# A change to a kernel

A Trainium2 kernel in Tile for eight cores. Each change is traced through the code before it is run; then its result is given, and at the end why.

## The inputs

From the reference program:

~~~python
kernel_name = 'mk_seq_preln_d1_jaxref_r2_cea20f'
~~~

The reference program's inputs, by name, type and shape, before any split over the cores:

~~~text
L0_attn_x: bfloat16 [4, 2048, 512]
L0_attn_ocr_context: bfloat16 [4, 1024, 512]
L0_attn_Wq: bfloat16 [512, 512]
L0_attn_bq: bfloat16 [512]
L0_attn_Wk: bfloat16 [512, 512]
L0_attn_bk: bfloat16 [512]
L0_attn_Wv: bfloat16 [512, 512]
L0_attn_bv: bfloat16 [512]
L0_attn_Wo: bfloat16 [512, 512]
L0_attn_bo: bfloat16 [512]
L0_attn_ocr_bias: bfloat16 [512]
L0_ffn_weight: bfloat16 [512, 512]
L0_ffn_bias: bfloat16 [512]
~~~

## The kernel

This version passes the check below.

~~~python
import math
from collections import deque
from contextlib import ExitStack
import ml_dtypes
import numpy as np
import concourse.bass as bass
from concourse import mybir
BF = mybir.dt.bfloat16
F32 = mybir.dt.float32
I32 = mybir.dt.int32
AF = mybir.ActivationFunctionType
ALU = mybir.AluOpType
AX = mybir.AxisListType
PSUM = bass.MemoryType.PSUM
D = 512
SCALE = 1.0 / math.sqrt(32.0)
BAND = 0.1
EPS = 1e-5
SAFE = (60.0 / SCALE) ** 2
def input_shard_spec():
    return {}
def _band_table():
    m = np.ones((128, 132), np.float32)
    for k in range(128):
        m[k, k:k + 5] = math.exp(BAND)
    return m.astype(ml_dtypes.bfloat16)
def _select_table():
    m = np.zeros((128, 32), np.float32)
    for f in range(128):
        m[f, 8 * (f // 32):8 * (f // 32) + 8] = 1.0
    return m.astype(ml_dtypes.bfloat16)
def _shift_table():
    m = np.zeros((128, 132), np.float32)
    for q in range(128):
        m[q, q:q + 5] = BAND / SCALE
    return m
def _edge_table():
    t = np.ones((8, 128, 4), np.float32)
    e = math.exp(BAND)
    for r in range(8):
        if r % 2 == 0:
            t[r, 0, 0] = t[r, 0, 1] = t[r, 1, 1] = e
        else:
            t[r, 126, 2] = t[r, 127, 2] = t[r, 127, 3] = e
    return t.reshape(1024, 4).astype(ml_dtypes.bfloat16)
def kernel(tc, ins, outs):
    nc = tc.nc
    out = outs[0][:].flatten_outer_dims()
    xf = ins["L0_attn_x"][:].flatten_outer_dims()
    pid = nc.partition_id()
    other = (pid // 2) * 2048 + (1 - pid % 2) * 1024
    ident_d = nc.inline_tensor(np.eye(128, dtype=ml_dtypes.bfloat16), name="ident_c")
    band_d = nc.inline_tensor(_band_table(), name="band_c")
    edge_d = nc.inline_tensor(_edge_table(), name="edge_c")
    sel_d = nc.inline_tensor(_select_table(), name="sel_c")
    shift_d = nc.inline_tensor(_shift_table(), name="shift_c")
    ENG = mybir.EngineType
    outer = ExitStack()
    cp = outer.enter_context(tc.tile_pool(name="const", bufs=1))
    big = outer.enter_context(tc.tile_pool(name="big", bufs=1))
    with ExitStack() as st:
        wk = st.enter_context(tc.tile_pool(name="work", bufs=2))
        ep = st.enter_context(tc.tile_pool(name="exp", bufs=5))
        gp = st.enter_context(tc.tile_pool(name="gather", bufs=2))
        sps = st.enter_context(tc.tile_pool(name="sps", bufs=3, space=PSUM))
        ops = st.enter_context(tc.tile_pool(name="ops", bufs=1, space=PSUM))
        mps = st.enter_context(tc.tile_pool(name="mps", bufs=1, space=PSUM))
        xt = {}
        def load_x(t, eng):
            x_t = big.tile([128, 2, D], BF, name=f"x{t}")
            off = pid * 1024 + t * 128 if t < 8 else other + (t - 8) * 128
            eng.dma_start(out=x_t[:], in_=xf[bass.ds(off, 256), :].rearrange("(j p) f -> p j f", p=128))
            xt[t], xt[t + 1] = x_t[:, 0, :], x_t[:, 1, :]
        wrow = {}
        def load_w(nm, a, eng):
            w = wk.tile([128, D], BF, name="wraw", bufs=4)
            src = ins["L0_ffn_weight" if nm == "f" else f"L0_attn_W{nm}"]
            eng.dma_start(out=w[:], in_=src[a * 128:(a + 1) * 128, :])
            wrow[nm, a] = w
        def col(nm, key):
            b = cp.tile([128, 4], BF, name=nm)
            nc.scalar.dma_start(out=b[:], in_=ins[key][:].rearrange("(g p) -> p g", p=128))
            return b
        def rowb(nm, key):
            b = cp.tile([128, D], BF, name=nm)
            nc.sync.dma_start(out=b[:], in_=ins[key][:].partition_broadcast(128))
            return b
        WT = {nm: big.tile([128, 4, D], BF, name=f"WT{nm}") for nm in "kqvof"}
        hT = big.tile([128, 4, 2048], BF, name="hT")
        KT = big.tile([128, 4, 2048], BF, name="KT")
        QT = big.tile([128, 4, 1024], BF, name="QT")
        V = big.tile([128, 16, D], BF, name="V")
        OT = big.tile([128, 4, 1024], BF, name="OT")
        acc = [big.tile([128, 2, 256], F32, name=f"acc{c}") for c in range(4)]
        ident = cp.tile([128, 128], BF, name="ident")
        band = cp.tile([128, 132], BF, name="band")
        edge = cp.tile([128, 4], BF, name="edge")
        load_x(0, nc.sync)
        nc.scalar.dma_start(out=ident[:], in_=ident_d[:, :])
        for nm in "kqv":
            load_w(nm, 0, nc.scalar)
        bk = col("bk", "L0_attn_bk")
        bq = col("bq", "L0_attn_bq")
        ob = col("ob", "L0_attn_ocr_bias")
        load_x(2, nc.sync)
        sel = cp.tile([128, 32], BF, name="sel")
        nc.scalar.dma_start(out=sel[:], in_=sel_d[:, :])
        bv = rowb("bv", "L0_attn_bv")
        nc.sync.dma_start(out=band[:], in_=band_d[:, :])
        nc.sync.dma_start(out=edge[:], in_=edge_d[bass.ds(pid * 128, 128), :])
        for t in range(4, 16, 2):
            load_x(t, nc.sync)
        bo = rowb("bo", "L0_attn_bo")
        fb = rowb("fb", "L0_ffn_bias")
        for nm in "qkvo":
            lo = 0 if nm == "o" else 128
            for i in range(4):
                nc.sync.dma_start_transpose(out=WT[nm][:, i, lo:], in_=ins[f"L0_attn_W{nm}"][lo:, i * 128:(i + 1) * 128])
        for a in range(4):
            load_w("f", a, nc.sync)
        zero = cp.tile([128, D], BF, name="zero")
        nc.vector.memset(zero[:], 0.0)
        ones = cp.tile([128, 32], BF, name="ones")
        nc.vector.memset(ones[:], 1.0)
        mhalf = cp.tile([128, 2], F32, name="mhalf")
        nc.vector.memset(mhalf[:], -0.5)
        bqf = cp.tile([128, 4], F32, name="bqf")
        bkf = cp.tile([128, 4], F32, name="bkf")
        def misc(shape, dt, pro=False):
            if pro:
                return sps.tile(shape, dt, name="pm", tag="S")
            return mps.tile(shape, dt, name="mm", tag="m")
        def copy(dst, src, eng):
            (nc.scalar.copy if eng == "a" else nc.vector.tensor_copy)(dst, src)
        def transpose4(src, dst, eng="v", pro=False):
            ps = misc([128, 4, 128], BF, pro)
            for i in range(4):
                nc.tensor.transpose(ps[:, i, :], src[:, i * 128:(i + 1) * 128], ident[:])
            copy(dst, ps[:], eng)
        def wt_block(nm, a, eng="v", src=None, pro=False):
            transpose4(wrow[nm, a] if src is None else src, WT[nm][:, :, a * 128:(a + 1) * 128], eng, pro)
        def stats(srcs, tag):
            n = len(srcs)
            mv = wk.tile([128, n, 2], F32, name="mv" + tag, bufs=3)
            for j, src in enumerate(srcs):
                s6 = wk.tile([128, 6], F32, name="s6" + tag, bufs=3)
                nc.vector.bn_stats(s6[:], src)
                nc.vector.bn_aggr(mv[:, j, :], s6[:])
            rs = wk.tile([128, n], F32, name="rs" + tag, bufs=3)
            nc.gpsimd.tensor_scalar(rs[:], mv[:, :, 1], EPS, None, op0=ALU.add)
            nc.gpsimd.tensor_tensor(rs[:], rs[:], mhalf[:, :n], op=ALU.pow)
            return mv, rs
        hs = {}
        lnst = {}
        def lns(p):
            lnst[p] = stats([xt[2 * p], xt[2 * p + 1]], "a")
        def lns1(p):
            lns(p)
        def lnh(p):
            mv, rs = lnst.pop(p)
            h = wk.tile([128, 2, D], BF, name="h", bufs=3)
            for j in range(2):
                nc.vector.tensor_scalar(h[:, j, :], xt[2 * p + j], mv[:, j, 0:1], rs[:, j:j + 1], op0=ALU.subtract, op1=ALU.mult)
            hs[p] = h
        def lnT(p, eng="v"):
            h = hs.pop(p)
            ps = misc([128, 4, 256], BF, True)
            for j in range(2):
                for i in range(4):
                    nc.tensor.transpose(ps[:, i, j * 128:(j + 1) * 128], h[:, j, i * 128:(i + 1) * 128], ident[:])
            copy(hT[:, :, p * 256:(p + 1) * 256], ps[:], eng)
        cur = {}
        def mm4(ps, lhsT, rhs, start, stop):
            for j in range(4):
                nc.tensor.matmul(ps[32 * j:32 * j + 32], lhsT[:, 32 * j:32 * j + 32], rhs, start=start, stop=stop,
                                 skip_group_check=True)
        def mm_T(ps, nm, g, lo, n, rng=range(4)):
            for i in rng:
                mm4(ps, WT[nm][:, i, g * 128:(g + 1) * 128], hT[:, i, lo:lo + n], i == 0, i == 3)
        def evac_T(ps, nm, g, lo, n, eng="v"):
            dst, bias = (QT, bqf) if nm == "q" else (KT, bkf)
            if eng == "a":
                nc.scalar.activation(dst[:, g, lo:lo + n], ps, AF.Identity, bias=bias[:, g:g + 1])
            else:
                nc.vector.tensor_scalar(dst[:, g, lo:lo + n], ps, bias[:, g:g + 1], None, op0=ALU.add)
        def mm_V(ps, g, tiles):
            for j, t in enumerate(tiles):
                for i in range(4):
                    mm4(ps[:, j, :], hT[:, i, t * 128:(t + 1) * 128], WT["v"][:, i, g * 128:(g + 1) * 128], i == 0, i == 3)
        def evac_V(ps, g, t0, n):
            nc.vector.tensor_tensor(V[:, t0:t0 + n, g * 128:(g + 1) * 128], ps,
                                    bv[:, g * 128:(g + 1) * 128].unsqueeze(1).to_broadcast([128, n, 128]), op=ALU.add)
        def proj_T(nm, g, lo, n, part):
            if part == 0:
                cur[nm] = misc([128, 512], F32)
            mm_T(cur[nm][:], nm, g, lo, n, (0, 1) if part == 0 else (2, 3))
            if part:
                evac_T(cur[nm][:], nm, g, lo, n)
        def proj_V(g, t0, n, part):
            if part == 0:
                cur["v"] = misc([128, 4, 128], F32)
            mm_V(cur["v"][:, 2 * part:2 * part + 2], g, range(t0 + 2 * part, t0 + 2 * part + 2))
            if part:
                evac_V(cur["v"][:], g, t0, n)
        def kq(p, ea="v", eb="v"):
            ps = misc([128, 2, 256], F32)
            for j, nm in enumerate("kq"):
                mm_T(ps[:, j, :], nm, 0, p * 256, 256)
            evac_T(ps[:, 0, :], "k", 0, p * 256, 256, ea)
            evac_T(ps[:, 1, :], "q", 0, p * 256, 256, eb)
        def vp(p):
            ps = misc([128, 2, 128], F32)
            mm_V(ps, 0, [2 * p, 2 * p + 1])
            evac_V(ps[:], 0, 2 * p, 2)
        def kp_(p):
            ps = misc([128, 256], F32)
            mm_T(ps[:], "k", 0, p * 256, 256)
            evac_T(ps[:], "k", 0, p * 256, 256)
        units = []
        done = {}
        def visit(g, q0, qn, kts, mode=""):
            nk = 512 // qn
            for i in range(0, len(kts), nk):
                units.append((g, q0, qn, kts[i:i + nk], i == 0, i + nk >= len(kts), mode))
        def kpairs(a, b):
            return list(range(2 * a, 2 * b))
        visit(0, 0, 256, kpairs(0, 2), "A")
        visit(0, 256, 256, kpairs(0, 3), "A")
        visit(0, 512, 256, kpairs(0, 4), "A")
        visit(0, 768, 256, kpairs(0, 4), "A")
        visit(0, 0, 256, kpairs(2, 8), "B")
        visit(0, 256, 256, kpairs(3, 8), "B")
        visit(0, 512, 256, kpairs(4, 8), "B")
        visit(0, 768, 256, kpairs(4, 8), "B")
        ALL = list(range(16))
        for c, g in [(0, 1), (1, 1), (2, 1), (0, 2), (1, 2), (0, 3), (1, 3), (2, 2), (2, 3)]:
            visit(g, c * 256, 256, ALL)
            if g == 3:
                done[len(units) - 1] = [2 * c, 2 * c + 1]
        for t in (6, 7):
            for g in (1, 2, 3):
                visit(g, t * 128, 128, ALL)
            done[len(units) - 1] = [t]
        NU = len(units)
        Es, Ss = {}, {}
        def qk(u):
            g, q0, qn, kts = units[u][:4]
            for hp in range(2):
                S = sps.tile([128, 2, len(kts), qn], F32, name="S", tag="S")
                Ss[u, hp] = S
            for k, kt in enumerate(kts):
                for hh in range(4):
                    nc.tensor.matmul(Ss[u, hh // 2][:, hh % 2, k, :], KT[32 * hh:32 * hh + 32, g, kt * 128:(kt + 1) * 128],
                                     QT[32 * hh:32 * hh + 32, g, q0:q0 + qn], start=True, stop=True)
        def exps(u):
            E = ep.tile([128, 4, len(units[u][3]), units[u][2]], BF, name="E", tag="E")
            Es[u] = E
            for hp in range(2):
                nc.scalar.activation(E[:, hp * 2:hp * 2 + 2], Ss.pop((u, hp))[:], AF.Exp, scale=SCALE)
        def bands(u):
            g, q0, qn, kts = units[u][:4]
            E = Es[u]
            for k, kt in enumerate(kts):
                lo, hi = max(kt * 128 - 2, q0), min(kt * 128 + 130, q0 + qn)
                todo = []
                if kt < 8 and lo < hi:
                    o = lo - (kt * 128 - 2)
                    todo.append((lo - q0, hi - q0, band[:, o:o + hi - lo]))
                if kt == 8 and q0 + qn == 1024:
                    todo.append((qn - 2, qn, edge[:, 0:2]))
                if kt == 15 and q0 == 0:
                    todo.append((0, 2, edge[:, 2:4]))
                for a, b, m in todo:
                    sl = E[:, :, k, a:b]
                    nc.vector.tensor_tensor(sl, sl, m.unsqueeze(1).to_broadcast([128, 4, b - a]), op=ALU.mult)
                    debt[0] += 0.06 + (b - a) * 0.0022
        def pv(u):
            g, q0, qn, kts, first, last, mode = units[u]
            E = Es.pop(u)
            if first:
                cur["o"] = ops.tile([128, 2, 256], F32, name="O")
            O = cur["o"]
            for k, kt in enumerate(kts):
                end = last and k == len(kts) - 1
                for hh in range(4):
                    nc.tensor.matmul(O[32 * hh:32 * hh + 32, 0, 0:qn], V[:, kt, g * 128 + hh * 32:g * 128 + hh * 32 + 32],
                                     E[:, hh, k, :], start=(first and k == 0), stop=end, skip_group_check=True)
                for hh in range(4):
                    nc.tensor.matmul(O[32 * hh:32 * hh + 32, 1, 0:qn], ones[:], E[:, hh, k, :],
                                     start=False, stop=end, skip_group_check=True)
        debt = [0.0]
        dq = deque()
        def fin(u, tail=False):
            g, q0, qn, kts, first, last, mode = units[u]
            if not last:
                return
            O = cur["o"]
            debt[0] += 0.65
            if mode == "A":
                nc.vector.tensor_copy(acc[q0 // 256][:], O[:])
                return
            if mode == "B":
                od = acc[q0 // 256]
                nc.vector.tensor_tensor(od[:], od[:], O[:], op=ALU.add)
            else:
                od = wk.tile([128, 2, 256], F32, name="od")
                nc.vector.tensor_copy(od[:, :, :qn], O[:, :, :qn])
            for q in range(0, qn, 128):
                dq.append(lambda q=q: nc.vector.reciprocal(od[:, 1, q:q + 128], od[:, 1, q:q + 128]))
            eng = nc.vector if tail else nc.gpsimd
            dq.append(lambda: eng.tensor_tensor(OT[:, g, q0:q0 + qn], od[:, 0, :qn], od[:, 1, :qn], op=ALU.mult))
        def quant(src, dst, tag, eng=None):
            peng = eng or nc.gpsimd
            s3 = src.rearrange("p (b k) -> p b k", k=32)
            am = wk.tile([128, 16], F32, name="am" + tag)
            sc = wk.tile([128, 16], F32, name="sc" + tag)
            y = wk.tile([128, 16, 32], F32, name="y" + tag)
            m = wk.tile([128, 16, 32], F32, name="m" + tag)
            inv = wk.tile([128, 16], F32, name="inv" + tag)
            nc.vector.tensor_reduce(am[:], s3, axis=AX.X, op=ALU.max, apply_absolute_value=True)
            nc.vector.tensor_scalar(sc[:], am[:], 1.0 / 7.5, 1e-30, op0=ALU.mult, op1=ALU.max)
            nc.vector.reciprocal(inv[:], sc[:])
            peng.tensor_tensor(y[:], s3, inv[:].unsqueeze(2).to_broadcast([128, 16, 32]), op=ALU.mult)
            yield
            nc.vector.tensor_scalar(m[:].bitcast(I32), y[:].bitcast(I32), 0x7F800000, None, op0=ALU.bitwise_and)
            nc.vector.tensor_scalar(m[:], m[:], 1.0, 1.5 * 2.0 ** 20, op0=ALU.max, op1=ALU.mult)
            yield
            nc.vector.tensor_tensor(y[:], y[:], m[:], op=ALU.add)
            nc.vector.tensor_tensor(y[:], y[:], m[:], op=ALU.subtract)
            peng.tensor_tensor(dst.rearrange("p (b k) -> p b k", k=32), y[:],
                               sc[:].unsqueeze(2).to_broadcast([128, 16, 32]), op=ALU.mult)
            yield
        ov = out.rearrange("(r t p) f -> p r t f", r=8, p=128)
        flags = {}
        def send(t, mine):
            w = D + 2 if t == FLAG_T else D
            every = gp.tile([128, 8, w], BF, name=f"every{w}", bufs=1 if w > D else 2)
            with tc.collective(replica_groups=[list(range(8))], shared_outs=[every[:]], sems=1) as cc:
                (recv,) = cc.sems
                inc = cc.remote_dma_broadcast_einops(every[:], mine[:], remote_sem=recv, repeat="R p f -> S p R f")
                cc.wait_inc(recv, inc, acquire=[every[:]])
            nc.sync.dma_start(out=ov[:, :, t, :], in_=every[:, :, 0:D])
            if w > D:
                flags["every"] = every
        gm = cp.tile([128, 6], F32, name="gm")
        def guard_pieces():
            out_ = []
            cur_sq = {}
            def sq(j):
                cur_sq[j] = hT[:, :, (j % 4) * 512:(j % 4 + 1) * 512]
                src = KT[:, :, j * 512:(j + 1) * 512] if j < 4 else QT[:, :, (j - 4) * 512:(j - 3) * 512]
                nc.vector.tensor_tensor(cur_sq[j], src, src, op=ALU.mult)
            def norm(j):
                ps = misc([128, 512], F32)
                for g in range(4):
                    nc.tensor.matmul(ps[32 * g:32 * g + 32], sel[:], cur_sq[j][:, g, :], start=True, stop=True,
                                     skip_group_check=True)
                nc.vector.tensor_reduce(gm[:, j:j + 1], ps[:], axis=AX.X, op=ALU.max)
                debt[0] += 0.3
            def flag():
                mx = cp.tile([128, 2], F32, name="gmx")
                nc.vector.tensor_reduce(mx[:, 0:1], gm[:, 0:4], axis=AX.X, op=ALU.max)
                nc.vector.tensor_reduce(mx[:, 1:2], gm[:, 4:6], axis=AX.X, op=ALU.max)
                nc.vector.tensor_tensor(mx[:, 0:1], mx[:, 0:1], mx[:, 1:2], op=ALU.mult)
                fl = cp.tile([128, 2], F32, name="gfl")
                nc.vector.tensor_scalar(fl[:, 0:1], mx[:, 0:1], SAFE, -1.0, op0=ALU.is_le, op1=ALU.mult)
                nc.vector.tensor_scalar(fl[:, 1:2], fl[:, 0:1], 1.0, None, op0=ALU.add)
                flags["own"] = fl
            for j in range(6):
                out_.append((1.1, lambda j=j: sq(j)))
                if j:
                    out_.append(("P", lambda j=j: norm(j - 1)))
            out_.append(("P", lambda: norm(5)))
            out_.append((0.4, flag))
            return deque(out_)
        def ffn(t, pro=False):
            s = {}
            def a0():
                s["A"] = misc([128, 512], F32, pro)
                s["xb"] = wk.tile([128, D], F32, name="xb")
                nc.gpsimd.tensor_tensor(s["xb"][:], xt[t], bo[:], op=ALU.add)
                for g in range(2):
                    mm4(s["A"], OT[:, g, t * 128:(t + 1) * 128], WT["o"][:, g, :], g == 0, False)
            def a1():
                for g in range(2, 4):
                    mm4(s["A"], OT[:, g, t * 128:(t + 1) * 128], WT["o"][:, g, :], False, g == 3)
                x1 = wk.tile([128, D], F32, name="x1")
                nc.vector.tensor_tensor(x1[:], s["A"][:], s["xb"][:], op=ALU.add)
                s["mv"], s["rs"] = stats([x1[:]], "f")
                s["x1"] = x1
            def d0():
                s["x1b"] = wk.tile([128, D], F32, name="x1b")
                nc.gpsimd.tensor_tensor(s["x1b"][:], s["x1"][:], fb[:], op=ALU.add)
                s["h2"] = wk.tile([128, D], F32, name="h2")
                nc.vector.tensor_scalar(s["h2"][:], s["x1"][:], s["mv"][:, 0, 0:1], s["rs"][:, 0:1], op0=ALU.subtract, op1=ALU.mult)
                s["xd"] = wk.tile([128, D], BF, name="xd")
                s["q"] = quant(s["h2"][:], s["xd"][:], "f", nc.vector if pro else None)
                next(s["q"])
            def tr():
                s["xdT"] = wk.tile([128, 4, 128], BF, name="xdT")
                transpose4(s["xd"], s["xdT"][:], "v", pro)
            def f0():
                s["F"] = misc([128, 512], F32, pro)
                for i in range(2):
                    mm4(s["F"], s["xdT"][:, i, :], WT["f"][:, i, :], i == 0, False)
            def f1():
                for i in range(2, 4):
                    mm4(s["F"], s["xdT"][:, i, :], WT["f"][:, i, :], False, i == 3)
                w = D + 2 if t == FLAG_T else D
                mine = gp.tile([128, w], BF, name=f"mine{w}", bufs=1 if w > D else 2)
                nc.vector.tensor_tensor(mine[:, 0:D], s["F"][:], s["x1b"][:], op=ALU.add)
                if w > D:
                    nc.vector.tensor_copy(mine[:, D:w], flags["own"][:, 1:2].to_broadcast([128, 2]))
                send(t, mine)
            nq = lambda: next(s["q"])
            return deque([("A", a0), ("B", a1), (1.45, d0), (0.75, nq), (1.3, nq), ("P", tr), ("A", f0), ("B", f1)])
        def wf_block(a):
            s = {}
            def q0():
                s["wd"] = wk.tile([128, D], BF, name="wd", bufs=4)
                s["q"] = quant(wrow["f", a][:], s["wd"][:], "f")
                next(s["q"])
            nq = lambda: next(s["q"])
            return [(1.0, q0), (0.75, nq), (1.3, nq)], ("P", lambda: wt_block("f", a, src=s["wd"]))
        first_use = {}
        for u, (g, q0, qn, kts, *_r) in enumerate(units):
            first_use.setdefault((g, "c", q0 // 512), u)
            for kt in kts:
                first_use.setdefault((g, "k", kt // 4), u)
        def proj_pieces(g):
            out_ = []
            def add(dl, fn, *args):
                out_.append((dl, "A", lambda: fn(*args, 0)))
                out_.append((dl, "B", lambda: fn(*args, 1)))
            for b in range(2):
                add(first_use[g, "c", b] - 2, proj_T, "q", g, b * 512, 512)
            for b in range(4):
                add(first_use[g, "k", b] - 2, proj_T, "k", g, b * 512, 512)
                add(first_use[g, "k", b], proj_V, g, b * 4, 4)
            return out_
        early = {
            0: [(vp, 1), (lnT, 2), (lns1, 3)], 1: [(kq, 2), (lnh, 3)], 2: [(vp, 2), (lnT, 3), (lns1, 4)], 3: [(kq, 3), (lnh, 4)],
            4: [(vp, 3), (lns1, 5)], 5: [(lnT, 4), (lnh, 5)], 6: [(kp_, 4), (lns1, 6)], 7: [(vp, 4)], 8: [(lnT, 5), (lnh, 6)],
            9: [(kp_, 5), (lns1, 7)], 10: [(vp, 5)], 11: [(lnT, 6), (lnh, 7)], 12: [(kp_, 6)], 13: [(vp, 6)], 14: [(lnT, 7)],
            15: [(kp_, 7)], 16: [(vp, 7)],
        }
        T_MAIN = 17
        FLAG_T = 5
        with tc.manual_schedule(engines={ENG.PE, ENG.Activation, ENG.DVE, ENG.Pool}):
            warm = misc([128, 512], F32)
            def heat(n):
                for _ in range(n):
                    nc.tensor.matmul(warm[:], zero[:, :128], zero[:], start=True, stop=True, skip_group_check=True)
            heat(10)
            lns(0)
            lns(1)
            wt_block("k", 0, "a", pro=True)
            wt_block("q", 0, "a", pro=True)
            nc.gpsimd.tensor_copy(bkf[:], bk[:])
            nc.gpsimd.tensor_tensor(bqf[:], bq[:], ob[:], op=ALU.add)
            heat(6)
            lnh(0)
            lnT(0)
            heat(3)
            lnh(1)
            wt_block("v", 0, "a", pro=True)
            kq(0, "a", "v")
            lnT(1)
            qk(0)
            vp(0)
            lns(2)
            kq(1, "a", "a")
            lnh(2)
            mp = sorted((p for g in (1, 2, 3) for p in proj_pieces(g)), key=lambda p: p[0])
            due = deque(p[0] for p in mp)
            main = deque(p[1:] for p in mp)
            wfq = deque()
            for a in range(4):
                d_, p_ = wf_block(a)
                wfq.extend(d_)
                main.append(p_)
            guard = guard_pieces()
            lists = [main, wfq, guard]
            lock = None
            def step(u, kinds):
                nonlocal lock
                pe = 0
                for L in list(lists):
                    if not L:
                        lists.remove(L)
                        continue
                    if L is wfq and u < 24 or L is guard and main:
                        continue
                    kind, fn = L[0]
                    if isinstance(kind, float) != (kinds == "d") or any(L is x for x in stepped):
                        continue
                    if kinds == "d":
                        if debt[0] < 1.2:
                            debt[0] += kind
                            L.popleft()
                            stepped.append(L)
                            fn()
                        continue
                    if pe or (lock is not None and lock is not L):
                        continue
                    pe = 1
                    debt[0] += (0.65 if L is main else 1.3) if kind == "B" else 0.35 if kind == "P" else 0
                    L.popleft()
                    stepped.append(L)
                    fn()
                    lock = L if kind == "A" else None
            start_at = {}
            for u in range(NU):
                stepped = []
                debt[0] = max(0.0, debt[0] - 1.81)
                exps(u)
                if u + 1 < NU:
                    qk(u + 1)
                if u > 1:
                    pv(u - 2)
                    fin(u - 2)
                    if u - 2 in done:
                        start_at[u + 1 + units[u - 2][2] // 128] = done[u - 2]
                if u > 0:
                    bands(u - 1)
                if dq:
                    dq.popleft()()
                    debt[0] += 0.87
                if u in start_at:
                    lists.extend(ffn(t) for t in start_at[u])
                for fn, p in early.get(u, ()):
                    fn(p)
                if u >= T_MAIN:
                    step(u, "d")
                    step(u, "p")
                    while len(due) > len(main):
                        due.popleft()
                    while due and due[0] <= u and len(due) <= len(main):
                        due.popleft()
                        kind, fn = main.popleft()
                        fn()
                        lock = main if kind == "A" else None
            bands(NU - 1)
            pv(NU - 2)
            fin(NU - 2)
            pv(NU - 1)
            fin(NU - 1, True)
            while dq:
                dq.popleft()()
            while lists:
                debt[0] = 0
                stepped = []
                step(999, "d")
                step(999, "p")
            for kind, fn in ffn(7, True):
                fn()
            anyf = wk.tile([128, 1], F32, name="anyf")
            nc.vector.tensor_reduce(anyf[:], flags["every"][:, :, D], axis=AX.X, op=ALU.max)
            anyb = wk.tile([128, 1], BF, name="anyb")
            nc.vector.tensor_copy(anyb[:], anyf[:])
            fps = misc([128, 512], F32, True)
            nc.tensor.matmul(fps[0:32, 0:1], ones[:], anyb[:], start=True, stop=True)
            flag_i = cp.tile([1, 1], I32, name="flag_i")
            nc.vector.tensor_copy(flag_i[:], fps[0:1, 0:1])
    unsafe = nc.values_load(flag_i[0:1, 0:1], min_val=0, max_val=128)
    with tc.If(unsafe > 0):
        _exact(tc, out, xf, cp, dict(WT=WT, KT=KT, V=V, hT=hT, ident=ident, bq=bqf, bk=bkf, bv=bv, bo=bo, fb=fb, mhalf=mhalf),
               shift_d)
    outer.close()
def _quant_block(nc, wk, src, dst):
    s3 = src.rearrange("p (b k) -> p b k", k=32)
    am = wk.tile([128, 16], F32, name="am")
    sc = wk.tile([128, 16], F32, name="sc")
    inv = wk.tile([128, 16], F32, name="inv")
    y = wk.tile([128, 16, 32], F32, name="y")
    m = wk.tile([128, 16, 32], F32, name="m")
    nc.vector.tensor_reduce(am[:], s3, axis=AX.X, op=ALU.max, apply_absolute_value=True)
    nc.vector.tensor_scalar(sc[:], am[:], 1.0 / 7.5, 1e-30, op0=ALU.mult, op1=ALU.max)
    nc.vector.reciprocal(inv[:], sc[:])
    nc.vector.tensor_tensor(y[:], s3, inv[:].unsqueeze(2).to_broadcast([128, 16, 32]), op=ALU.mult)
    nc.vector.tensor_scalar(m[:].bitcast(I32), y[:].bitcast(I32), 0x7F800000, None, op0=ALU.bitwise_and)
    nc.vector.tensor_scalar(m[:], m[:], 1.0, 1.5 * 2.0 ** 20, op0=ALU.max, op1=ALU.mult)
    nc.vector.tensor_tensor(y[:], y[:], m[:], op=ALU.add)
    nc.vector.tensor_tensor(y[:], y[:], m[:], op=ALU.subtract)
    nc.vector.tensor_tensor(dst.rearrange("p (b k) -> p b k", k=32), y[:],
                            sc[:].unsqueeze(2).to_broadcast([128, 16, 32]), op=ALU.mult)
def _exact(tc, out, xf, cp, T, shift_d):
    nc = tc.nc
    WT, KT, V, hT, ident = T["WT"], T["KT"], T["V"], T["hT"], T["ident"]
    with ExitStack() as st:
        c1 = st.enter_context(tc.tile_pool(name="xconst", bufs=1))
        wk = st.enter_context(tc.tile_pool(name="xwork", bufs=1))
        ps = st.enter_context(tc.tile_pool(name="xps", bufs=2, space=PSUM))
        shift = c1.tile([128, 132], F32, name="shift")
        nc.sync.dma_start(out=shift[:], in_=shift_d[:, :])
        S = c1.tile([128, 2056], F32, name="Sx")
        nc.vector.memset(S[:], 0.0)
        def norm(src, dst):
            s6 = wk.tile([128, 6], F32, name="s6")
            mv = wk.tile([128, 2], F32, name="mv")
            rs = wk.tile([128, 1], F32, name="rs")
            nc.vector.bn_stats(s6[:], src)
            nc.vector.bn_aggr(mv[:], s6[:])
            nc.gpsimd.tensor_scalar(rs[:], mv[:, 1:2], EPS, None, op0=ALU.add)
            nc.gpsimd.tensor_tensor(rs[:], rs[:], T["mhalf"][:, 0:1], op=ALU.pow)
            nc.vector.tensor_scalar(dst, src, mv[:, 0:1], rs[:], op0=ALU.subtract, op1=ALU.mult)
        def transpose(src, dst, n):
            p = ps.tile([128, 4, 128], BF, name="tp")
            for i in range(n):
                nc.tensor.transpose(p[:, i, :], src[:, i * 128:(i + 1) * 128], ident[:])
            nc.vector.tensor_copy(dst, p[:, 0:n, :])
        with tc.For_i(0, 8192, 2048) as b0:
            for t in range(16):
                x = wk.tile([128, D], BF, name="x", bufs=2)
                nc.sync.dma_start(out=x[:], in_=xf[bass.ds(b0 + t * 128, 128), :])
                h = wk.tile([128, D], BF, name="h")
                norm(x[:], h[:])
                transpose(h, hT[:, :, t * 128:(t + 1) * 128], 4)
            for g in range(4):
                for b in range(4):
                    p = ps.tile([128, 512], F32, name="p")
                    for i in range(4):
                        nc.tensor.matmul(p[:], WT["k"][:, i, g * 128:(g + 1) * 128], hT[:, i, b * 512:(b + 1) * 512],
                                         start=(i == 0), stop=(i == 3))
                    nc.vector.tensor_scalar(KT[:, g, b * 512:(b + 1) * 512], p[:], T["bk"][:, g:g + 1], None, op0=ALU.add)
            for t in range(16):
                p = ps.tile([128, 512], F32, name="p")
                for i in range(4):
                    nc.tensor.matmul(p[:], hT[:, i, t * 128:(t + 1) * 128], WT["v"][:, i, :], start=(i == 0), stop=(i == 3))
                nc.vector.tensor_tensor(V[:, t, :], p[:], T["bv"][:], op=ALU.add)
            with tc.For_i(0, 2048, 128) as q0:
                qt = wk.tile([128, 4, 128], BF, name="qt")
                hq = wk.tile([128, 4, 128], BF, name="hq")
                nc.vector.tensor_copy(hq[:], hT[:, :, bass.ds(q0, 128)])
                for g in range(4):
                    p = ps.tile([128, 512], F32, name="p")
                    for i in range(4):
                        nc.tensor.matmul(p[:, 0:128], WT["q"][:, i, g * 128:(g + 1) * 128], hq[:, i, :],
                                         start=(i == 0), stop=(i == 3))
                    nc.vector.tensor_scalar(qt[:, g, :], p[:, 0:128], T["bq"][:, g:g + 1], None, op0=ALU.add)
                O = wk.tile([128, D], BF, name="O")
                for hd in range(16):
                    g, r = hd // 4, 32 * (hd % 4)
                    for b in range(4):
                        p = ps.tile([128, 512], F32, name="p")
                        nc.tensor.matmul(p[:], qt[r:r + 32, g, :], KT[r:r + 32, g, b * 512:(b + 1) * 512], start=True, stop=True)
                        nc.vector.tensor_copy(S[:, 4 + b * 512:4 + (b + 1) * 512], p[:])
                    diag = S[:, bass.ds(q0 + 2, 132)]
                    nc.vector.tensor_tensor(diag, diag, shift[:], op=ALU.add)
                    mx = wk.tile([128, 1], F32, name="mx")
                    nc.vector.tensor_reduce(mx[:], S[:, 4:2052], axis=AX.X, op=ALU.max)
                    nc.vector.tensor_scalar(mx[:], mx[:], -SCALE, None, op0=ALU.mult)
                    P = wk.tile([128, 2048], BF, name="P")
                    den = wk.tile([128, 1], F32, name="den")
                    nc.scalar.activation(P[:], S[:, 4:2052], AF.Exp, bias=mx[:], scale=SCALE, accum_out=den[:])
                    nc.vector.reciprocal(den[:], den[:])
                    PT = wk.tile([128, 16, 128], BF, name="PT")
                    for b in range(4):
                        transpose(P[:, b * 512:(b + 1) * 512], PT[:, b * 4:(b + 1) * 4, :], 4)
                    p = ps.tile([128, 512], F32, name="p")
                    for t in range(16):
                        nc.tensor.matmul(p[:, 0:32], PT[:, t, :], V[:, t, hd * 32:(hd + 1) * 32], start=(t == 0), stop=(t == 15))
                    nc.vector.tensor_scalar(O[:, hd * 32:(hd + 1) * 32], p[:, 0:32], den[:], None, op0=ALU.mult)
                OTt = wk.tile([128, 4, 128], BF, name="OTt")
                transpose(O, OTt[:], 4)
                A = ps.tile([128, 512], F32, name="p")
                for g in range(4):
                    nc.tensor.matmul(A[:], OTt[:, g, :], WT["o"][:, g, :], start=(g == 0), stop=(g == 3))
                x = wk.tile([128, D], BF, name="xq")
                nc.sync.dma_start(out=x[:], in_=xf[bass.ds(b0 + q0, 128), :])
                x1 = wk.tile([128, D], F32, name="x1")
                nc.vector.tensor_tensor(x1[:], A[:], T["bo"][:], op=ALU.add)
                nc.vector.tensor_tensor(x1[:], x1[:], x[:], op=ALU.add)
                h2 = wk.tile([128, D], F32, name="h2")
                norm(x1[:], h2[:])
                xd = wk.tile([128, D], BF, name="xd")
                _quant_block(nc, wk, h2[:], xd[:])
                xdT = wk.tile([128, 4, 128], BF, name="xdT")
                transpose(xd, xdT[:], 4)
                F = ps.tile([128, 512], F32, name="p")
                for i in range(4):
                    nc.tensor.matmul(F[:], xdT[:, i, :], WT["f"][:, i, :], start=(i == 0), stop=(i == 3))
                nc.vector.tensor_tensor(x1[:], x1[:], T["fb"][:], op=ALU.add)
                y = wk.tile([128, D], BF, name="yo")
                nc.vector.tensor_tensor(y[:], F[:], x1[:], op=ALU.add)
                nc.sync.dma_start(out=out[bass.ds(b0 + q0, 128), :], in_=y[:])
~~~

## The check

Each version is built for the chip and then run in the instruction-level simulator with its race detector on. The run must end, and the outputs must be finite and agree with the reference within bounds. A version can fail by a data race, a semaphore race, a deadlock, NaN or inf, wrong values, a read of memory that it has not written, or a refusal by the build. The simulator fills memory that was never written with NaN and refuses most reads of bytes that still belong to an earlier tile. Tile gives a tile its slot at its first write; tiles of one tag take their slots in the order in which the code first writes them, while other ready work may be reordered; a deadlock over slots is found when the kernel is built.

## Change 1, to the kernel above

~~~diff
--- before.py
+++ after.py
@@ -91,7 +91,8 @@
         QT = big.tile([128, 4, 1024], BF, name="QT")
         V = big.tile([128, 16, D], BF, name="V")
         OT = big.tile([128, 4, 1024], BF, name="OT")
-        acc = [big.tile([128, 2, 256], F32, name=f"acc{c}") for c in range(4)]
+        acc_all = big.tile([128, 4, 2, 256], F32, name="acc")
+        acc = [acc_all[:, c] for c in range(4)]
         ident = cp.tile([128, 128], BF, name="ident")
         band = cp.tile([128, 132], BF, name="band")
         edge = cp.tile([128, 4], BF, name="edge")
@@ -122,6 +123,8 @@
         nc.vector.memset(zero[:], 0.0)
         ones = cp.tile([128, 32], BF, name="ones")
         nc.vector.memset(ones[:], 1.0)
+        gflag = cp.tile([128, 2], F32, name="gflag")
+        nc.vector.memset(gflag[:], 0.0)
         mhalf = cp.tile([128, 2], F32, name="mhalf")
         nc.vector.memset(mhalf[:], -0.5)
         bqf = cp.tile([128, 4], F32, name="bqf")
@@ -297,11 +300,11 @@
             O = cur["o"]
             debt[0] += 0.65
             if mode == "A":
-                nc.vector.tensor_copy(acc[q0 // 256][:], O[:])
+                nc.vector.tensor_copy(acc[q0 // 256], O[:])
                 return
             if mode == "B":
                 od = acc[q0 // 256]
-                nc.vector.tensor_tensor(od[:], od[:], O[:], op=ALU.add)
+                nc.vector.tensor_tensor(od, od, O[:], op=ALU.add)
             else:
                 od = wk.tile([128, 2, 256], F32, name="od")
                 nc.vector.tensor_copy(od[:, :, :qn], O[:, :, :qn])
@@ -323,7 +326,7 @@
             peng.tensor_tensor(y[:], s3, inv[:].unsqueeze(2).to_broadcast([128, 16, 32]), op=ALU.mult)
             yield
             nc.vector.tensor_scalar(m[:].bitcast(I32), y[:].bitcast(I32), 0x7F800000, None, op0=ALU.bitwise_and)
-            nc.vector.tensor_scalar(m[:], m[:], 1.0, 1.5 * 2.0 ** 20, op0=ALU.max, op1=ALU.mult)
+            peng.tensor_scalar(m[:], m[:], 1.0, 1.5 * 2.0 ** 20, op0=ALU.max, op1=ALU.mult)
             yield
             nc.vector.tensor_tensor(y[:], y[:], m[:], op=ALU.add)
             nc.vector.tensor_tensor(y[:], y[:], m[:], op=ALU.subtract)
@@ -342,52 +345,58 @@
             nc.sync.dma_start(out=ov[:, :, t, :], in_=every[:, :, 0:D])
             if w > D:
                 flags["every"] = every
-        gm = cp.tile([128, 6], F32, name="gm")
-        def guard_pieces():
-            out_ = []
-            cur_sq = {}
-            def sq(j):
-                cur_sq[j] = hT[:, :, (j % 4) * 512:(j % 4 + 1) * 512]
-                src = KT[:, :, j * 512:(j + 1) * 512] if j < 4 else QT[:, :, (j - 4) * 512:(j - 3) * 512]
-                nc.vector.tensor_tensor(cur_sq[j], src, src, op=ALU.mult)
-            def norm(j):
-                ps = misc([128, 512], F32)
-                for g in range(4):
-                    nc.tensor.matmul(ps[32 * g:32 * g + 32], sel[:], cur_sq[j][:, g, :], start=True, stop=True,
-                                     skip_group_check=True)
-                nc.vector.tensor_reduce(gm[:, j:j + 1], ps[:], axis=AX.X, op=ALU.max)
-                debt[0] += 0.3
-            def flag():
-                mx = cp.tile([128, 2], F32, name="gmx")
-                nc.vector.tensor_reduce(mx[:, 0:1], gm[:, 0:4], axis=AX.X, op=ALU.max)
-                nc.vector.tensor_reduce(mx[:, 1:2], gm[:, 4:6], axis=AX.X, op=ALU.max)
-                nc.vector.tensor_tensor(mx[:, 0:1], mx[:, 0:1], mx[:, 1:2], op=ALU.mult)
-                fl = cp.tile([128, 2], F32, name="gfl")
-                nc.vector.tensor_scalar(fl[:, 0:1], mx[:, 0:1], SAFE, -1.0, op0=ALU.is_le, op1=ALU.mult)
-                nc.vector.tensor_scalar(fl[:, 1:2], fl[:, 0:1], 1.0, None, op0=ALU.add)
-                flags["own"] = fl
-            for j in range(6):
-                out_.append((1.1, lambda j=j: sq(j)))
-                if j:
-                    out_.append(("P", lambda j=j: norm(j - 1)))
-            out_.append(("P", lambda: norm(5)))
-            out_.append((0.4, flag))
-            return deque(out_)
+        gmk = cp.tile([128, 4], F32, name="gmk")
+        gmq = cp.tile([128, 4], F32, name="gmq")
+        sq = acc_all[:].rearrange("p a b c -> p (a b c)").bitcast(BF)
+        def guard_pieces(g):
+            def sqk():
+                nc.gpsimd.tensor_tensor(sq[:, 0:2048], KT[:, g, :], KT[:, g, :], op=ALU.mult)
+            def sqq():
+                nc.gpsimd.tensor_tensor(sq[:, 2048:3072], QT[:, g, :], QT[:, g, :], op=ALU.mult)
+            def norms(lo, n, dst):
+                ps = misc([128, 512], F32, True)
+                for j in range(n):
+                    nc.tensor.matmul(ps[32 * j:32 * j + 32], sel[:], sq[:, lo + j * 512:lo + (j + 1) * 512], start=True,
+                                     stop=True, skip_group_check=True)
+                nc.vector.tensor_reduce(dst[0:32 * n, g:g + 1], ps[0:32 * n], axis=AX.X, op=ALU.max)
+            return deque([(0.0, sqk), (0.0, sqq), ("wait", None), ("wait", None), ("X", lambda: norms(0, 4, gmk)), ("wait", None),
+                          ("X", lambda: norms(2048, 2, gmq))])
+        def guard_flag():
+            nrm = []
+            for i, (gsrc, n) in enumerate(((gmk, 128), (gmq, 64))):
+                gb = wk.tile([128, 4], BF, name="gb")
+                nc.vector.tensor_copy(gb[:n], gsrc[:n])
+                gt = misc([4, 128], BF, True)
+                nc.tensor.transpose(gt[:, :n], gb[:n], ident[:n, :n])
+                mx = cp.tile([4, 32], F32, name=f"gmx{i}")
+                nc.vector.tensor_reduce(mx[:], gt[:, :n].rearrange("p (b m) -> p m b", m=32), axis=AX.X, op=ALU.max)
+                nrm.append(mx)
+            ok = cp.tile([4, 32], F32, name="gok")
+            nc.vector.tensor_tensor(ok[:], nrm[0][:], nrm[1][:], op=ALU.mult)
+            nc.vector.tensor_scalar(ok[:], ok[:], SAFE, None, op0=ALU.is_le)
+            low = cp.tile([4, 1], F32, name="glow")
+            nc.vector.tensor_reduce(low[:], ok[:], axis=AX.X, op=ALU.min)
+            nc.vector.tensor_scalar(gflag[0:4, :], low[:].to_broadcast([4, 2]), -1.0, 1.0, op0=ALU.mult, op1=ALU.add)
         def ffn(t, pro=False):
             s = {}
-            def a0():
-                s["A"] = misc([128, 512], F32, pro)
+            def xb():
                 s["xb"] = wk.tile([128, D], F32, name="xb")
                 nc.gpsimd.tensor_tensor(s["xb"][:], xt[t], bo[:], op=ALU.add)
-                for g in range(2):
-                    mm4(s["A"], OT[:, g, t * 128:(t + 1) * 128], WT["o"][:, g, :], g == 0, False)
+            def wo(lo, hi):
+                if lo == 0:
+                    s["A"] = misc([128, 512], F32, pro)
+                for g in range(lo, hi):
+                    mm4(s["A"], OT[:, g, t * 128:(t + 1) * 128], WT["o"][:, g, :], g == 0, g == 3)
+            def x1():
+                s["x1"] = wk.tile([128, D], F32, name="x1")
+                nc.vector.tensor_tensor(s["x1"][:], s["A"][:], s["xb"][:], op=ALU.add)
+                s["mv"], s["rs"] = stats([s["x1"][:]], "f")
+            def a0():
+                xb()
+                wo(0, 2)
             def a1():
-                for g in range(2, 4):
-                    mm4(s["A"], OT[:, g, t * 128:(t + 1) * 128], WT["o"][:, g, :], False, g == 3)
-                x1 = wk.tile([128, D], F32, name="x1")
-                nc.vector.tensor_tensor(x1[:], s["A"][:], s["xb"][:], op=ALU.add)
-                s["mv"], s["rs"] = stats([x1[:]], "f")
-                s["x1"] = x1
+                wo(2, 4)
+                x1()
             def d0():
                 s["x1b"] = wk.tile([128, D], F32, name="x1b")
                 nc.gpsimd.tensor_tensor(s["x1b"][:], s["x1"][:], fb[:], op=ALU.add)
@@ -410,10 +419,35 @@
                 mine = gp.tile([128, w], BF, name=f"mine{w}", bufs=1 if w > D else 2)
                 nc.vector.tensor_tensor(mine[:, 0:D], s["F"][:], s["x1b"][:], op=ALU.add)
                 if w > D:
-                    nc.vector.tensor_copy(mine[:, D:w], flags["own"][:, 1:2].to_broadcast([128, 2]))
+                    nc.vector.tensor_copy(mine[:, D:w], gflag[:])
                 send(t, mine)
+            def f_tail():
+                F = [misc([128, 256], F32, True) for _ in range(2)]
+                mine = gp.tile([128, 2, 256], BF, name="mine2", tag="mine512", bufs=2)
+                for j in range(2):
+                    for i in range(4):
+                        mm4(F[j], s["xdT"][:, i, :], WT["f"][:, i, j * 256:(j + 1) * 256], i == 0, i == 3)
+                    nc.vector.tensor_tensor(mine[:, j, :], F[j][:], s["x1b"][:, j * 256:(j + 1) * 256], op=ALU.add)
+                every = gp.tile([128, 2, 8, 256], BF, name="every2", tag="every512", bufs=2)
+                with tc.collective(replica_groups=[list(range(8))], shared_outs=[every[:]], sems=2) as cc:
+                    incs = [cc.remote_dma_broadcast_einops(every[:, j], mine[:, j, :], remote_sem=cc.sems[j],
+                                                           repeat="R p f -> S p R f") for j in range(2)]
+                    for j in range(2):
+                        cc.wait_inc(cc.sems[j], incs[j], acquire=[every[:, j]])
+                for j in range(2):
+                    nc.sync.dma_start(out=ov[:, :, t, j * 256:(j + 1) * 256], in_=every[:, j])
             nq = lambda: next(s["q"])
-            return deque([("A", a0), ("B", a1), (1.45, d0), (0.75, nq), (1.3, nq), ("P", tr), ("A", f0), ("B", f1)])
+            if pro:
+                def rest():
+                    wo(3, 4)
+                    x1()
+                    d0()
+                    nq()
+                    nq()
+                    tr()
+                    f_tail()
+                return xb, lambda: wo(0, 3), rest
+            return deque([("A", a0), ("B", a1), (1.45, d0), (0.4, nq), (1.3, nq), ("P", tr), ("A", f0), ("B", f1)])
         def wf_block(a):
             s = {}
             def q0():
@@ -445,12 +479,14 @@
             15: [(kp_, 7)], 16: [(vp, 7)],
         }
         T_MAIN = 17
-        FLAG_T = 5
+        FLAG_T = 4
         with tc.manual_schedule(engines={ENG.PE, ENG.Activation, ENG.DVE, ENG.Pool}):
             warm = misc([128, 512], F32)
             def heat(n):
                 for _ in range(n):
                     nc.tensor.matmul(warm[:], zero[:, :128], zero[:], start=True, stop=True, skip_group_check=True)
+            pre = wk.tile([128, 1], F32, name="pre")
+            nc.scalar.activation(pre[:], mhalf[:, 0:1], AF.Exp)
             heat(10)
             lns(0)
             lns(1)
@@ -467,9 +503,10 @@
             kq(0, "a", "v")
             lnT(1)
             qk(0)
+            exps(0)
+            kq(1, "a", "a")
             vp(0)
             lns(2)
-            kq(1, "a", "a")
             lnh(2)
             mp = sorted((p for g in (1, 2, 3) for p in proj_pieces(g)), key=lambda p: p[0])
             due = deque(p[0] for p in mp)
@@ -479,8 +516,9 @@
                 d_, p_ = wf_block(a)
                 wfq.extend(d_)
                 main.append(p_)
-            guard = guard_pieces()
-            lists = [main, wfq, guard]
+            guards = [guard_pieces(g) for g in range(4)]
+            lists = [main, wfq]
+            tail_xb, tail_wo, tail_rest = ffn(7, True)
             lock = None
             def step(u, kinds):
                 nonlocal lock
@@ -489,7 +527,7 @@
                     if not L:
                         lists.remove(L)
                         continue
-                    if L is wfq and u < 24 or L is guard and main:
+                    if L is wfq and u < 24:
                         continue
                     kind, fn = L[0]
                     if isinstance(kind, float) != (kinds == "d") or any(L is x for x in stepped):
@@ -513,7 +551,8 @@
             for u in range(NU):
                 stepped = []
                 debt[0] = max(0.0, debt[0] - 1.81)
-                exps(u)
+                if u:
+                    exps(u)
                 if u + 1 < NU:
                     qk(u + 1)
                 if u > 1:
@@ -530,6 +569,17 @@
                     lists.extend(ffn(t) for t in start_at[u])
                 for fn, p in early.get(u, ()):
                     fn(p)
+                if u >= 32 and guards and len(main) <= 4 + 20 * (len(guards) - 1):
+                    kind, fn = guards[0].popleft()
+                    if fn:
+                        fn()
+                        debt[0] += 0.65 if kind == "X" else 0.0
+                    if not guards[0]:
+                        guards.pop(0)
+                        if not guards:
+                            guard_flag()
+                if u == 120:
+                    tail_xb()
                 if u >= T_MAIN:
                     step(u, "d")
                     step(u, "p")
@@ -543,6 +593,7 @@
             bands(NU - 1)
             pv(NU - 2)
             fin(NU - 2)
+            tail_wo()
             pv(NU - 1)
             fin(NU - 1, True)
             while dq:
@@ -552,8 +603,7 @@
                 stepped = []
                 step(999, "d")
                 step(999, "p")
-            for kind, fn in ffn(7, True):
-                fn()
+            tail_rest()
             anyf = wk.tile([128, 1], F32, name="anyf")
             nc.vector.tensor_reduce(anyf[:], flags["every"][:, :, D], axis=AX.X, op=ALU.max)
             anyb = wk.tile([128, 1], BF, name="anyb")
~~~

### Trace

1. The diff, hunk by hunk.
 - `acc_all` replaces four `acc` tiles: `[128, 4, 2, 256]` F32, 8192 bytes per partition.
 - `gflag` [128, 2] is zeroed once.
 - `fin` drops `[:]` on `acc[...]`.
 - In `quant`, one `m` operation moves to `peng`.
 - The guard becomes per head group g, through `sq`, a BF view of `acc_all`, plus `gmk`, `gmq` and PSUM tag "S".
 - `ffn` is split into `xb`, `wo` and `x1`; `f_tail` sends two halves with `sems=2`.
 - `FLAG_T` goes from 5 to 4, and a one-element Exp `pre` is added.
 - `exps(0)` and `kq(1)` move before `vp(0)`.
 - The guards run from the unit loop at `u >= 32`, `tail_xb` at 120, `tail_wo` before the last `pv`, and `tail_rest` last.

2. Unit numbers, on which the later steps rest. Mode A takes 2+3+4+4 = 13 units (0-12). Mode B takes 6+5+4+4 = 19 (13-31). The nine full visits have 8 units each: (0,1) at 32, (1,1) 40, (2,1) 48, (0,2) 56, (1,2) 64, (0,3) 72, (1,3) 80, (2,2) 88, (2,3) 96-103. Six visits with qn = 128 have 4 units each, so NU = 128.

3. Does `sq` overwrite a live accumulator? `sq` holds 4096 BF elements. `sq[:, 0:2048]` is bytes 0-4095, that is acc[0] and acc[1]; `sq[:, 2048:3072]` is bytes 4096-6143, acc[2]. The mode B `fin` for acc[2] comes from unit 27 at u=29, and its three `dq` entries are popped at u=29, 30 and 31. The first `sqk` is at u=32 and the first `sqq` at u=33. acc[3] ends at u=35, but bytes 6144-8191 are never in `sq`. This closes by program order, with Tile's tracked dependencies on the one tile.

4. When does each guard start? The gate is `len(main) <= 4 + 20 * (len(guards) - 1)`. `proj_pieces` gives (2+4+4)*2 = 20 entries per g, and four "P" entries follow, so main begins at 64. The thresholds are 64 for g=0, 44 for g=1, 24 for g=2 and 4 for g=3. The gate supposes that main holds all of g=1, then all of g=2, then all of g=3. Is that its order?

5. Main is `sorted(..., key=lambda p: p[0])`, by deadline.
 - g=1: q block 0 at 30, k and V at 30 to 38, q block 1 at 48-2 = 46. All twenty come before 54.
 - g=2: q block 0 at 54, k and V at 54 to 62. Block 1 of q is first used by visit (2,2) at unit 88, so its deadline is 86.
 - g=3: q block 0 at 70, k and V at 70 to 78, q block 1 at 96-2 = 94.

 The order is therefore twenty of g=1, eighteen of g=2, eighteen of g=3, then the two pieces of q block 1 of g=2 (entries 57 and 58), then those of g=3 (59 and 60). The supposition fails for g=2.

6. How fast is main drained? `step(u, "p")` runs from `T_MAIN = 17`. Main is first in `lists`, its kinds are strings, and "p" pieces are not gated by debt. `wfq` holds only float kinds, and the first `ffn` list arrives after unit 103. So one main entry is popped per trip: entry n at u = 16+n. The `due` loop could pop sooner: at u=30, 14 entries are gone against 8 due; at u=38, 22 are gone, covering everything due; at u=46, 30 are gone. It forces nothing through u=58.

7. Guard g=0 occupies u=32 to 38 (seven entries). At u=39, 22 entries are gone and main has 42, so g=1 runs at u=39 to 45. Its QT and KT are complete, since entry 20 was popped at u=36. Then g=2 waits for length 24. Entry 40 is popped at the end of u=56, so at u=57 the gate passes and `sqk` runs; at u=58, with length 23, `sqq` runs.

8. What has been written to QT[:, 2, :] at u=58? `sqq` is `nc.gpsimd.tensor_tensor(sq[:, 2048:3072], QT[:, g, :], QT[:, g, :], op=ALU.mult)`, all 1024 columns. For g=2 the only writers are `proj_T("q", 2, 0, 512)`, done, and `proj_T("q", 2, 512, 512)`, whose B half does the `evac_T`. That half is entry 58, at u=74. `kq` writes group 0 only. Columns 512-1023 of QT[:, 2] therefore have no writer traced before the read, and QT is a `bufs=1` tile in `big`, with no memset. Can Tile move the write ahead? The later write becomes a write after the read and is held behind it; dependencies follow traced order. So the read meets memory never written, on every schedule. KT of g=2 is complete by entry 38, so only `sqq` is affected.

9. Where the contents would go: NaN squares in `sq[:, 2560:3072]`, then the `norms(2048, 2, gmq)` matmul into partitions 32-63, then `gmq[32:64, 2]`. Whether the run stops at the read or at a NaN, the source is the unwritten half.

10. g=3: the gate is length 4, first true after entry 60 at u=76, so the guard runs from u=77 and `guard_flag` is traced at u=83. Every projection is then finished. Tile 4's `ffn` starts after unit 103, so the read of `gflag` follows its write.

11. Does `tail_xb` at u=120 hold an `xb` slot too long? Tiles 4 and 5 join `lists` at u=105+1+2-... computed properly: `start_at[u + 1 + units[u - 2][2] // 128]` with u=105 and qn=256 gives 108. Tile 6 ends at unit 115, so u=117 and the start is 119. Only tile 6's `xb` can come near or after the tail's, so two slots serve both.

12. PSUM "S" tiles: `norms` takes one and frees it after its `tensor_reduce`; `tail_wo` holds one through `tail_rest`, while `step` uses `mps`. No wait closes on itself. `peng.tensor_scalar` on `m` reads SBUF only, so the Trainium skill's ban on GpSimd in PSUM is respected; `sqk` and `sqq` are SBUF only too. The bf16 transpose `gt` has an even column count (128 or 64), matching the pairing rule.

13. `f_tail` gives each half its own semaphore, and each `wait_inc` acquires its own half of `every` before its DMA. No mixing of increments shows.

14. Weighing: the only fault found is step 8, and it is certain: the threshold 24 counts pieces, while the deadline sort puts q block 1 of g=2 behind g=3. The forecast is a read of unwritten QT columns at u=58. A report worded as NaN on the way is the nearest alternative.

Verdict before the run: it reads memory that it has not written, or goes out of bounds (chance of passing: 4 in 100).

### Result

The version read memory that it had not written, or went out of bounds.

~~~text
concourse.bass_interp.WorkerFailure: Worker process crashed during simulation: 1 (exit code 1), 2 (exit code 1), 3 (exit code 1), 4 (exit code 1), 5 (exit code 1), 6 (exit code 1), 7 (exit code 1), 8 (exit code 1)
Worker 1 raised RuntimeError: Attempt to read data for sbuf tensor QT_132 (id: 13) accessed memory that's partially uninitialized
(The other workers' errors are in this exception's `raised`, and on stderr.)
~~~

## Trying a fix

Step 8 found this fault: `QT_132`, reported by worker 1 as partially uninitialized, is `QT`, whose columns 512-1023 of group 2 `sqq` reads at u=58, before entry 58 writes them. The group 2 threshold must be 6; 64, 44 and 4 already suit the other groups.

~~~diff
--- before.py
+++ after.py
@@ -570,5 +570,5 @@
                 for fn, p in early.get(u, ()):
                     fn(p)
-                if u >= 32 and guards and len(main) <= 4 + 20 * (len(guards) - 1):
+                if u >= 32 and guards and len(main) <= (4, 6, 44, 64)[len(guards) - 1]:
                     kind, fn = guards[0].popleft()
                     if fn:
~~~

Group 2 now runs at u=75 to 81, after entry 58 at u=74. Group 3 follows at u=82 to 88, so `guard_flag` still precedes tile 4's `ffn`, which starts at u=108. No tile grows. The later guards shift the debt a little beside tiles 0 and 1. The main risk is code that the crash kept from running, chiefly the flag reduction and the two-semaphore tail send. Chance of passing: 85 in 100.

The patched version passed the check.

The run confirms that ordering group 2's guard behind entry 58 cures the fault; it was not run on a chip. "The group 2 threshold must be 6" is false: at 7, `sqk` would run at u=74 and `sqq` at u=75, also after entry 58. The patch gives up the earlier start, though `KT` was complete. Its literals are tied to this piece order; the sort key is another place to mend.

## Why change 1 failed

The rule is the check's: an instruction like this `tensor_tensor` may not read unwritten memory. Before the change, `L is guard and main` held the guard back until main was empty, so every projection had been traced before any square.

By the code, a chip would be harmed too: the safety flag would rest on leftover bytes instead of those queries, so a large norm there could be missed (not run).

The trace in hindsight. Steps 5, 7 and 8 decided it, with the right cause. Step 6 has two false statements. "14 entries are gone against 8 due": at u=30 only four entries, q block 0 and k block 0, have deadline 30. "the first `ffn` list arrives after unit 103": tiles 0 and 1 finish with unit 79, whose `fin` runs at u=81, so their lists arrive at u=84. Neither changes the drain: a smaller count of due entries forces nothing more, and main is empty after u=80, before the first `ffn` list arrives. Step 12 overstates one hold: "`tail_wo` holds one through `tail_rest`" is not so, because `x1` inside `tail_rest` is the last reader of `s["A"]`, so that slot is released before `tr` and `f_tail` run; its conclusion stands, and the patched version built and ran. Step 3 says of bytes 6144-8191 that they "are never in `sq`"; that is false, because `sq` is a view of all 8192 bytes of `acc_all`. What holds is that the guards touch only columns 0-3071 of `sq`, so acc[3] is left alone. The result settles step 9's doubt: the read itself was refused.

To carry over. When a check is moved among deadline-sorted pieces and gated by how many remain, list the sorted order per group and confirm that the last writer of every column it reads has been popped before that read is traced.
